# A change to a kernel

A Trainium2 kernel in raw Bass. Each change is traced through the code before it is run; then its result is given, and at the end why.

## The inputs

The reference program's inputs, by name, type and shape:

~~~text
x: float32 [6250, 256]
src: int32 [200000]
dst: int32 [200000]
edge_attr_128: float32 [200000, 128]
node_vec1: float32 [6250, 1]
node_vec1_n2: float32 [6250, 1]
L0_gnn_z_in: float32 [512, 256]
L0_gnn_z_out: float32 [512, 256]
L0_gnn_W_cent: float32 [1, 256]
L0_gnn_b_cent: float32 [256]
L0_gnn_W_vor: float32 [1, 256]
L0_gnn_b_vor: float32 [256]
L0_gnn_W_sum: float32 [128, 256]
L0_gnn_b_sum: float32 [256]
L0_ffn_router_w: float32 [8, 256]
L0_ffn_w1: float32 [8, 256, 256]
L0_ffn_b1: float32 [8, 256]
L0_ffn_w2: float32 [8, 256, 256]
L0_ffn_b2: float32 [8, 256]
L1_gnn_Wq: float32 [256, 256]
L1_gnn_bq: float32 [256]
L1_gnn_Wk: float32 [256, 256]
L1_gnn_bk: float32 [256]
L1_gnn_Wv: float32 [256, 256]
L1_gnn_bv: float32 [256]
L1_gnn_Wo: float32 [256, 256]
L1_gnn_bo: float32 [256]
L1_ffn_Wr: float32 [256, 8]
L1_ffn_br: float32 [8]
L1_ffn_W1: float32 [8, 256, 512]
L1_ffn_b1: float32 [8, 512]
L1_ffn_W2: float32 [8, 512, 256]
L1_ffn_b2: float32 [8, 256]
L1_ffn_gamma: float32 [256]
L1_ffn_beta: float32 [256]
~~~

## The kernel

This version passes the check below. Parts that the changes do not touch are left out, as marked.

~~~python
from contextlib import ExitStack
import concourse.bass as bass
from concourse import mybir
F32 = mybir.dt.float32
BF16 = mybir.dt.bfloat16
I32 = mybir.dt.int32
U32 = mybir.dt.uint32
ALU = mybir.AluOpType
ACT = mybir.ActivationFunctionType
AX = mybir.AxisListType
P = 128
N = 6250
E = 200000
D = 256
FE = 128
NB = -(-N // P)
LASTP = N - (NB - 1) * P
CB = 7
NC = NB // CB
CN = CB * P
HEADS = 8
HD = D // HEADS
HW = HD + 1
KW = D + HEADS * HW
SW = HEADS * HW + HEADS
# ... lines 26 to 30 left out
LP = 125
EC = E // LP
KC = 2048
KEYS = P * KC
NODE0 = 1000
SPARE = NB * P
PADBIT = 13
DUMMY = ((SPARE + NODE0) << 18) | (1 << PADBIT)
GB = 8
L1 = 1568
LH = L1 // 2
KH = KC // 2
B1 = L1 // GB
RING1 = 4
RING_OH = 12
PLACES = P * L1
SUMROWS = PLACES + P + 1
S = 4
L2 = 1712
RP = L2 // S
ROWS = P * RP
RB = 4
SB = RB * S
B2 = RP // RB
# ... lines 55 to 57 left out
STROWS = ROWS + P + 1
QROWS = ROWS + NB * P
PADS = 3
class Steps:
    def __init__(self, eng, sem):
        self.eng, self.sem, self.n = eng, sem, 0
# ... lines 64 to 68 left out
    def then(self, ins):
        self.add(ins)
        self.wait()
# ... lines 72 to 76 left out
def allocate(nc, ctx):
# ... lines 78 to 80 left out
    m.sem = lambda name: ctx.enter_context(nc.semaphore(name))
    m.sort_sems = [m.sem(name) for name in ("sort_steps", "sort_turned", "sort_halves")]
    m.bank = [ctx.enter_context(nc.psum_tensor(f"bank{k}", [P, 512], F32)) for k in range(8)]
# ... lines 84 to 88 left out
    m.flip = sb("flip", [P, 8])
    m.trash1 = sb("trash1", [P, 1])
    m.trash2 = sb("trash2", [P, 1])
    m.outdeg = sb("outdeg", [P, NB])
    m.has = sb("has", [P, NB])
    m.lastpos = sb("lastpos", [P, 2, NB], I32)
    m.hashalf = sb("hashalf", [P, 2, NB])
    m.lastrow = sb("lastrow", [P, NB], I32)
    m.firstrow = sb("firstrow", [P, NB], I32)
    m.zidx = sb("zidx", [P, 2, NB], I32)
    m.idx2 = sb("idx2", [P, L2], I32)
    m.padneg = sb("padneg", [P, L2])
# ... lines 101 to 103 left out
    m.q0idx = sb("q0idx", [P, 1], I32)
    m.big = sb("big", [P, 46400])
    return m
def cut(region, at, *dims, dt=None):
# ... lines 108 to 113 left out
    if dt is not None:
        v = v.bitcast(dt)
    names = "abcd"[:len(dims)]
    if len(dims) > 1:
# ... lines 118 to 127 stand in the diff
        self.done = self.base + self.final
        self.turn_done = self.turn0 + 7 * 2 * self.banks
        self.half_done = self.half0 + 7 * (self.banks + self.banks // 2)
    def flipped(self, j):
        return 1 + self.in_rows + sum(2 + self.bits + i for i in range(j)) + 1
    def turned(self, j):
        return self.flipped(j) + 1 + j
    def buf(self, n):
# ... lines 136 to 143 stand in the diff
    each = 2.5 * plan.width / KC
    def halves(x, d):
        return x.rearrange("p (g two d) -> p g two d", two=2, d=d)
    def step(d, mirrored):
        src, dst = halves(plan.buf(n), d), halves(plan.buf(n + 1), d)
        dve.wait_ge(s_step, plan.base + n)
        if mirrored:
            v.tensor_tensor(dst[:, :, 0, :], src[:, :, 0, :], src[:, :, 1, ::-1], ALU.min)
            v.tensor_tensor(dst[:, :, 1, :], src[:, :, 1, :], src[:, :, 0, ::-1], ALU.max).then_inc(s_step, 1)
# ... lines 153 to 159 stand in the diff
        d = 1 << (k - 1)
        step(d, d > 1)
        n += 1
        yield each
        while d > 1:
            d //= 2
            step(d, False)
            n += 1
# ... lines 168 to 174 stand in the diff
        d = 1 << j
        to = plan.buf(n + 1)
        for b in range(nb):
# ... lines 178 to 183 stand in the diff
        ins.then_inc(s_step, 1)
        n += 1
        yield 2 * each
        while d > 1:
            d //= 2
            step(d, False)
            n += 1
            yield each
        assert n == plan.turned(j)
# ... lines 193 to 198 stand in the diff
        ins.then_inc(s_step, 1)
        n += 1
        yield 2 * each
        d = pairs // 2
        while d >= 1:
            step(d, False)
            n += 1
            yield each
# ... lines 207 to 213 stand in the diff
        for b in range(plan.banks):
            for q in range(4 * b, 4 * b + 4):
                tr = pe.transpose(bank[b][:, (q % 4) * P:(q % 4 + 1) * P], x[:, q * P:(q + 1) * P], m.ident[:, :])
            tr.then_inc(s_turn, 1)
        x = plan.buf(plan.turned(j))
        pe.wait_ge(s_step, plan.base + plan.turned(j))
        for b in plan.order():
# ... lines 221 to 228 stand in the diff
            act.wait_ge(s_turn, plan.turn0 + 2 * nb * j + b + 1)
            upper = bank[b][:, :].rearrange("p (g two d) -> p g two d", two=2, d=d)[:, :, 1, :]
            nc.scalar.activation(half[:, b * 256:(b + 1) * 256].rearrange("p (g d) -> p g d", d=d), upper,
                                 ACT.Copy).then_inc(s_half, 1)
        for b in range(nb // 2):
            act.wait_ge(s_turn, plan.turn0 + 2 * nb * j + nb + 2 * b + 2)
            nc.scalar.activation(half[:, b * 512:(b + 1) * 512], bank[b + nb // 2][:, :], ACT.Copy).then_inc(s_half, 1)
def layout_first(m):
# ... lines 237 to 240 left out
    z.half, at = cut(m.big, at, 1024)
    z.src, at = cut(m.big, at, EC, dt=I32)
    z.dst, at = cut(m.big, at, EC, dt=I32)
    z.eid, at = cut(m.big, at, EC, dt=I32)
    z.t1, at = cut(m.big, at, LH + 1, dt=I32)
    z.idx1, at = cut(m.big, at, L1, dt=I32)
    z.goes1, at = cut(m.big, at, L1)
    z.last1, at = cut(m.big, at, 2, 3)
    z.prev1, at = cut(m.big, at, 1, dt=I32)
    z.pint, at = cut(m.big, at, 1, dt=I32)
    z.bits, at = cut(m.big, at, 8, dt=I32)
    z.rows, at = cut(m.big, at, RING1, GB, FE)
    z.zeros, at = cut(m.big, at, 1024)
    z.iota_jt, at = cut(m.big, at, P, GB, dt=BF16)
    z.zb, at = cut(m.big, at, P, dt=BF16)
    z.nlo, at = cut(m.big, at, EC, dt=BF16)
    z.nhi, at = cut(m.big, at, EC, dt=BF16)
# ... lines 258 to 265 left out
    z.saved, at = cut(m.big, at, FE)
# ... lines 267 to 269 left out
    z.nrow_i, at = cut(m.big, at, P, dt=I32)
    z.ends, at = cut(m.big, at, 3)
    z.offs, at = cut(m.big, at, 3)
    z.table, at = cut(m.big, at, 3, P, dt=I32)
    z.trash, at = cut(m.big, at, 2, P, dt=I32)
    z.node, at = cut(m.big, at, NB)
    z.turned, at = cut(m.big, at, 7, 64)
    z.tmp, at = cut(m.big, at, 2, NB)
    z.padk, at = cut(m.big, at, NB, dt=I32)
    z.t2, at = cut(m.big, at, L2 + 1, dt=I32)
    z.prev2, at = cut(m.big, at, 1, dt=I32)
    z.rown, at = cut(m.big, at, RP)
    z.rowi, at = cut(m.big, at, RP, dt=I32)
    z.tails = []
    for _half in range(2):
        q, at = tail_layout(m, at, FE)
# ... lines 286 to 288 left out
def onehot_layout(m, at):
    q = Mem()
    q.lo, at = cut(m.big, at, P, GB, dt=BF16)
    q.hi, at = cut(m.big, at, 64, GB, dt=BF16)
    return q, at
def make_keys(v, st, z, h, part):
    xi, yi = z.x[:, 0:KH].bitcast(I32), z.y[:, 0:KH].bitcast(I32)
# ... lines 296 to 299 left out
def read_places(v, st, z, h):
    own = slice(h * LH, (h + 1) * LH)
    st.then(v.tensor_scalar(z.idx1[:, own], z.t1[:, 0:LH], (1 << 18) - 1, None, ALU.bitwise_and))
    st.then(v.tensor_scalar(z.t1, z.t1, 18, None, ALU.logical_shift_right))
    st.add(v.tensor_tensor(z.goes1[:, h * LH + 1:(h + 1) * LH], z.t1[:, 1:LH], z.t1[:, 0:LH - 1], ALU.is_equal))
    st.then(v.tensor_scalar(z.prev1, z.prev1, 18, None, ALU.logical_shift_right))
    st.add(v.tensor_scalar(z.last1[:, h, 0:2], z.t1[:, LH - 1:LH + 1], float(-NODE0), None, ALU.add))
    st.then(v.tensor_scalar(z.last1[:, h, 2:3], z.prev1, float(-NODE0), None, ALU.add))
def load_places(q, t, z, h, s_loaded):
    at = h * P * KH
# ... lines 310 to 322 stand in the diff
    s_keys, s_t1 = sem("keys1_stored"), sem("keys1_loaded")
    with nc.Block() as block:
        @block.gpsimd
        def _(pool):
            st = Steps(pool, s_pc)
            st.add(pool.iota(z.eid, [[1, EC]], base=0, channel_multiplier=EC))
# ... lines 329 to 338 left out
            st.add(pool.iota(m.trash1[:, :], [[0, 1]], base=PLACES, channel_multiplier=1,
                             allow_small_or_imprecise_dtypes=True))
            st.add(pool.iota(m.trash2[:, :], [[0, 1]], base=ROWS, channel_multiplier=1,
                             allow_small_or_imprecise_dtypes=True))
            st.add(pool.iota(z.node, [[P, NB]], base=0, channel_multiplier=1, allow_small_or_imprecise_dtypes=True))
            st.add(pool.memset(z.zeros, 0.0))
            st.add(pool.memset(z.zb, 0.0))
            st.add(pool.memset(f.nodes, 0.0))
            st.add(pool.memset(z.trash[:, 0, :], PLACES + P))
            st.add(pool.memset(z.trash[:, 1, :], ROWS + P))
            st.wait()
            for k in range(GB):
# ... lines 351 to 353 left out
        def _(sp):
# ... lines 355 to 358 left out
            sp.wait_ge(s_step, plan.done)
            sp.dma_start(t["keys1"][0:P * KH].rearrange("(p k) -> p k", p=P),
                         plan.buf(plan.final).bitcast(I32)).then_inc(s_keys, 16)
            sp.wait_ge(s_keys, 16)
            load_places(sp, t, z, 0, s_t1)
            sp.wait_ge(s_in2, 16)
        @block.vector
        def _(dve):
# ... lines 367 to 371 left out
            st.add(v.memset(z.x[:, 0:KH].bitcast(I32), DUMMY))
            dve.wait_ge(s_pc, 2)
            for j in range(8):
                st.add(v.tensor_scalar(z.bits[:, j:j + 1], z.pint, j, 1, ALU.logical_shift_right, ALU.bitwise_and))
            st.wait()
            st.then(v.tensor_copy(m.flip[:, :], z.bits))
            st.then(v.tensor_scalar(m.flip[:, :], m.flip[:, :], -2.0, 1.0, ALU.mult, ALU.add))
            st.then(v.tensor_copy(z.half[:, 0:8], m.flip[:, :]))
            st.add(v.tensor_tensor(m.flip[:, 0:7], z.half[:, 0:7], z.half[:, 1:8], ALU.mult))
# ... lines 381 to 387 stand in the diff
        @block.tensor
        def _(pe):
            pe.wait_ge(s_cst, 1)
# ... lines 391 to 397 stand in the diff
    q = Tail()
    q.cont, at = cut(m.big, at, 1)
    q.same, at = cut(m.big, at, 1)
    q.rep, at = cut(m.big, at, 1)
    q.look, at = cut(m.big, at, 1, dt=I32)
    q.row_i, at = cut(m.big, at, 1, dt=I32)
    q.row_f, at = cut(m.big, at, 1)
    q.to, at = cut(m.big, at, 1)
    q.to_i, at = cut(m.big, at, 1, dt=I32)
# ... lines 407 to 409 left out
def tail_groups(dve, v, st, q, last, bank, s_need, s_turned, s_look, done=0):
# ... lines 411 to 414 left out
    st.then(v.scalar_tensor_tensor(out=q.rep, in0=q.same, scalar=0.5, in1=q.cont, op0=ALU.is_lt, op1=ALU.mult))
# ... lines 416 to 419 left out
def tail_places(dve, v, st, q, trash):
    st.then(v.tensor_copy(q.row_f, q.row_i))
    st.then(v.tensor_scalar(q.row_f, q.row_f, trash, None, ALU.subtract))
    st.then(v.tensor_tensor(q.row_f, q.row_f, q.rep, ALU.mult))
    st.then(v.tensor_tensor(q.to, q.row_f, trash, ALU.add))
# ... lines 425 to 431 stand in the diff
    s_oh, s_ohfree, s_hist = sem("count_onehots_ready"), sem("count_onehots_free"), sem("counts_ready")
    s_pre, s_offs, s_turn5 = sem("prefix_ends"), sem("prefix_offsets"), sem("prefix_turned")
    s_tab, s_tabst = sem("tables_ready"), sem("tables_stored")
# ... lines 435 to 445 stand in the diff
            for b in range(B1):
                r = b % RING1
                if b == B1 // 2:
                    pool.wait_ge(s_late, 1)
                if b >= RING1:
                    pool.wait_ge(s_st[r], 16 * (b // RING1))
                    pool.wait_ge(s_scan, GB * (b - RING1 + 1))
                for k in range(GB):
                    c = b * GB + k
                    pool.indirect_dma_start(out=z.rows[:, r, k, :], out_offset=None, in_=w["edge_attr_128"][:, :],
                                            in_offset=bass.IndirectOffsetOnAxis(ap=z.idx1[:, c:c + 1], axis=0)
                                            ).then_inc(s_g[r], 16)
            pool.wait_ge(s_tabst, 96)
            for h, q in enumerate(z.tails):
                pool.wait_ge(s_look, h + 1)
                pool.indirect_dma_start(out=q.row_i, out_offset=None, in_=t["lastpos"][h][:, :],
                                        in_offset=bass.IndirectOffsetOnAxis(ap=q.look, axis=0)).then_inc(s_found, 16)
            pool.wait_ge(s_found, 32)
            for r in range(RING1):
                pool.wait_ge(s_st[r], 16 * (B1 // RING1))
            pool.wait_ge(s_trash, 32)
            for q in z.tails:
                pool.indirect_dma_start(out=q.main, out_offset=None, in_=t["sums"][:, :],
                                        in_offset=bass.IndirectOffsetOnAxis(ap=q.row_i, axis=0)).then_inc(s_main, 16)
            pool.wait_ge(s_fix, 2)
            for h, q in enumerate(z.tails):
                pool.indirect_dma_start(out=t["sums"][:, :], out_offset=bass.IndirectOffsetOnAxis(ap=q.to_i, axis=0),
                                        in_=q.main, in_offset=None).then_inc(s_fixed, 16)
# ... lines 474 to 496 stand in the diff
            yield 0.2
            dve.wait_ge(s_lt1, 32)
            read_places(v, st, z, 1)
            v.memset(z.goes1[:, LH:LH + 1], 0.0).then_inc(s_late, 1)
            yield 4.0
            for k, index in enumerate((z.src, z.dst)):
                as_int = z.half.bitcast(I32)
                for lo in range(0, EC, 800):
# ... lines 505 to 511 left out
                for b in range(HB):
                    u = k * HB + b
                    r, col = u % RING_OH, slice(b * GB, (b + 1) * GB)
                    if u >= RING_OH:
                        dve.wait_ge(s_ohfree, u - RING_OH + 1)
                    v.tensor_tensor(z.onehots[r].lo, z.iota_jt, z.nlo[:, col].unsqueeze(1).to_broadcast([P, P, GB]), ALU.is_equal)
                    v.tensor_tensor(z.onehots[r].hi, z.iota_jt[:, 0:64, :], z.nhi[:, col].unsqueeze(1).to_broadcast([P, 64, GB]),
                                    ALU.is_equal).then_inc(s_oh, 1)
                    yield 1.9
            dve.wait_ge(s_ohfree, 2 * HB)
            dve.wait_ge(s_hist, 1)
            for k, counts in enumerate((bank[4][:, 0:64], bank[4][:, 64:128], bank[5][:, 0:64])):
# ... lines 524 to 529 left out
            for k in range(2):
                st.add(v.tensor_tensor_scan(z.cum[0:64, k], z.hist[0:64, k], z.zeros[0:64, 0:P], 0.0, ALU.add, ALU.add))
# ... lines 532 to 534 left out
            st.then(v.tensor_tensor_scan(z.cum[0:64, 2], z.nrow[0:64, :], z.zeros[0:64, 0:P], 0.0, ALU.add, ALU.add))
# ... lines 536 to 543 left out
            st.then(v.tensor_scalar(z.table[0:64], z.cum[0:64], -1.0, 0.0, ALU.add, ALU.max))
            v.tensor_scalar(z.table[0:64, 1], z.table[0:64, 1], float(P * LH), None, ALU.add).then_inc(s_tab, 1)
# ... lines 546 to 549 left out
            ind, cumr, rows = (z.turned[:, k, 0:NB] for k in (2, 5, 6))
            deg, cum = m.outdeg[:, :], z.turned[:, 3, 0:NB]
            pad, gap = z.tmp[:, 0, :], z.tmp[:, 1, :]
            st.add(v.tensor_tensor(deg, z.turned[:, 0, 0:NB], z.turned[:, 1, 0:NB], ALU.add))
            st.add(v.tensor_scalar(m.hashalf[:, :, :], z.turned[:, 0:2, 0:NB], 1.0, None, ALU.min))
            st.then(v.tensor_scalar(z.turned[:, 3:5, 0:NB], z.turned[:, 3:5, 0:NB], -1.0, 0.0, ALU.add, ALU.max))
            st.add(v.tensor_scalar(m.lastpos[:, 0, :], z.turned[:, 3, 0:NB], 0.0, None, ALU.add))
            st.add(v.tensor_scalar(m.lastpos[:, 1, :], z.turned[:, 4, 0:NB], float(P * LH), None, ALU.add))
            st.add(v.tensor_scalar(m.has[:, :], deg, 1.0, None, ALU.min))
            st.add(v.tensor_scalar(m.lastrow[:, :], cumr, -1.0, 0.0, ALU.add, ALU.max))
            st.add(v.tensor_scalar(m.zidx[:, 0, :], ind, float(DEG), None, ALU.min))
            st.add(v.tensor_scalar(m.zidx[:, 1, :], deg, float(DEG), None, ALU.min))
            st.add(v.scalar_tensor_tensor(out=pad, in0=rows, scalar=float(S), in1=deg, op0=ALU.mult, op1=ALU.subtract))
            st.then(v.tensor_tensor(cumr, cumr, rows, ALU.subtract))
            yield 2.5
            st.then(v.scalar_tensor_tensor(out=gap, in0=z.node, scalar=float(ROWS), in1=cumr, op0=ALU.add, op1=ALU.subtract))
            st.then(v.scalar_tensor_tensor(out=rows, in0=rows, scalar=0.5, in1=gap, op0=ALU.is_lt, op1=ALU.mult))
            st.then(v.tensor_tensor(m.firstrow[:, :], cumr, rows, ALU.add))
            st.then(v.tensor_scalar(gap, z.node, float(-SPARE), None, ALU.add))
            yield 1.0
            xi, yi = z.x.bitcast(I32), z.y.bitcast(I32)
            st.then(v.memset(xi, DUMMY))
            yield 1.5
            for lo in range(0, EC, 800):
# ... lines 574 to 577 left out
                st.then(v.tensor_tensor(xi[0:LP, part], yi[0:LP, part], z.dst[0:LP, part], ALU.bitwise_or))
                yield 1.2
            for k in range(PADS):
                st.then(v.scalar_tensor_tensor(out=cum, in0=pad, scalar=float(k) + 0.5, in1=gap, op0=ALU.is_gt, op1=ALU.mult))
                st.then(v.tensor_scalar(z.padk, cum, float(SPARE + NODE0), None, ALU.add))
# ... lines 583 to 589 stand in the diff
            yield 0.2
            dve.wait_ge(s_t2, 32)
            st.add(v.tensor_scalar(z.rowi, z.t2[:, 0:L2:S], 18, None, ALU.logical_shift_right))
            st.then(v.tensor_scalar(m.idx2[:, :], z.t2[:, 0:L2], (1 << PADBIT) - 1, None, ALU.bitwise_and))
            yield 1.5
# ... lines 595 to 598 left out
            st.add(v.tensor_scalar(m.q0idx[:, :], z.rown[:, 0:1], float(-NODE0), float(SPARE - 1), ALU.add, ALU.min))
            st.then(v.tensor_scalar(z.rowi[:, 0:1], z.t2[:, L2:L2 + 1], 18, None, ALU.logical_shift_right))
            st.add(v.tensor_scalar(m.last2[:, 1:2], z.rowi[:, 0:1], float(-NODE0), None, ALU.add))
            st.add(v.tensor_scalar(m.reset[:, :], m.goes[:, :], 1.0, BIG, ALU.subtract, ALU.mult))
            st.then(v.tensor_scalar(z.prev2, z.prev2, 18, None, ALU.logical_shift_right))
            st.add(v.tensor_scalar(m.last2[:, 2:3], z.prev2, float(-NODE0), None, ALU.add))
            yield 2.5
            st.then(v.tensor_scalar(z.t2[:, 0:L2], z.t2[:, 0:L2], PADBIT, 1, ALU.logical_shift_right, ALU.bitwise_and))
            yield 1.0
            st.then(v.tensor_scalar(m.padneg[:, :], z.t2[:, 0:L2], -BIG, None, ALU.mult))
            yield 1.0
            for h, q in enumerate(z.tails):
                tail_groups(dve, v, st, q, z.last1[:, h], bank[6], s_need, s_turned, s_look, h)
            v.tensor_copy(q.same, q.cont).then_inc(s_eq, 1)
            yield 3.0
        @block.vector
        def _(dve):
            v = nc.vector
# ... lines 617 to 622 stand in the diff
                    if cost is None:
                        return until
                    spent += cost
                return spent
            spent = spend(8.0, spent)
            for b in range(B1):
                r = b % RING1
# ... lines 630 to 642 stand in the diff
                pass
            dve.wait_ge(s_found, 32)
            for q in z.tails:
                tail_places(dve, v, st, q, m.trash1[:, :])
            dve.wait_ge(s_prod, 1)
            dve.wait_ge(s_main, 32)
            for h, q in enumerate(z.tails):
                v.tensor_tensor(q.main, q.main, bank[7][:, h * P:(h + 1) * P], ALU.add).then_inc(s_fix, 1)
        @block.tensor
        def _(pe):
            sort_tensor(pe, m, late, s_step, s_turn)
            for k in range(2):
                pe.matmul(bank[4 + k][:, :P], lhsT=z.zb, rhs=z.zb, start=True, stop=True, skip_group_check=True)
            for u in range(2 * HB):
                r, k = u % RING_OH, u // HB
                later = 64 * (u * 2 // HB) if k == 0 else 0
                pe.wait_ge(s_oh, u + 1)
                for j in range(GB):
# ... lines 661 to 663 left out
            pe.wait_ge(s_ohfree, 2 * HB)
# ... lines 665 to 673 left out
            for k, x in enumerate((z.cum[0:64, 0], z.cum[0:64, 1], z.cum[0:64, 2], z.nrow[0:64, :])):
                tr = pe.transpose(bank[7][:, k * 64:(k + 1) * 64], x, m.ident[0:64, 0:64])
            tr.then_inc(s_turn5, 1)
            sort_tensor(pe, m, plan, s_step, s_turn)
            for h, q in enumerate(z.tails):
# ... lines 679 to 710 stand in the diff
    for b in range(CB):
        st.add(v.bn_stats(stats[:, b, :], x[:, b, :]))
    st.wait()
    st.add(v.tensor_copy(rstd[:, 0, 0:1], stats[:, 0, 0:1]))
# ... lines 715 to 722 left out
class Banks:
    def __init__(self, banks):
        self.banks, self.n = banks, 0
    def next(self):
        self.n += 1
        return self.banks[(self.n - 1) % len(self.banks)]
def node_inputs(m):
# ... lines 730 to 740 left out
    f.nodes, at = cut(m.big, at, 2, NB)
# ... lines 742 to 745 left out
NODE_WORDS = 2 * 2 * NE * D + 6 * D + D + 4 * NE + 6 * D + 3 * D + 2 * NB + CB * D
def load_node_inputs(act, f, w):
    for k in range(2):
        put(act.dma_start(f.w1[:, k], w["L0_ffn_w1"].rearrange("e (k p) f -> p k e f", p=P)[:, k]), f.loaded)
        put(act.dma_start(f.w2[:, k], w["L0_ffn_w2"].rearrange("e (k p) f -> p k e f", p=P)[:, k]), f.loaded)
    loads = [
        (f.wqkv[:, :, 0], w["L1_gnn_Wq"].rearrange("(k p) f -> p k f", p=P)),
        (f.wqkv[:, :, 1], w["L1_gnn_Wk"].rearrange("(k p) f -> p k f", p=P)),
        (f.wqkv[:, :, 2], w["L1_gnn_Wv"].rearrange("(k p) f -> p k f", p=P)),
        (f.wsum, w["L0_gnn_W_sum"]),
        (f.rowc[:, 0], w["L0_gnn_W_cent"].to_broadcast([P, D])),
        (f.rowc[:, 1], w["L0_gnn_b_cent"].unsqueeze(0).to_broadcast([P, D])),
        (f.rowc[:, 2], w["L0_gnn_W_vor"].to_broadcast([P, D])),
        (f.rowc[:, 3], w["L0_gnn_b_vor"].unsqueeze(0).to_broadcast([P, D])),
        (f.rowc[:, 4], w["L0_gnn_b_sum"].unsqueeze(0).to_broadcast([P, D])),
        (f.rowc[:, 5], w["L1_gnn_bq"].unsqueeze(0).to_broadcast([P, D])),
        (f.bkv[:, 0:D], w["L1_gnn_bk"].unsqueeze(0).to_broadcast([P, D])),
        (f.bkv[:, D:2 * D], w["L1_gnn_bv"].unsqueeze(0).to_broadcast([P, D])),
        (f.b2[0:NE, :], w["L0_ffn_b2"]),
    ]
    for dst, src in loads:
        put(act.dma_start(dst, src), f.loaded)
    for e in range(NE):
        put(act.dma_start(f.b1[:, 2 * e:2 * e + 2], w["L0_ffn_b1"][e, :].rearrange("(k p) -> p k", p=P),
                          allow_slow_non_contiguous=True), f.loaded)
    for k in range(2):
        put(act.dma_start(f.router[:, k, :], w["L0_ffn_router_w"][:, k * P:(k + 1) * P].rearrange("e p -> p e"),
                          allow_slow_non_contiguous=True), f.loaded)
    for k, name in enumerate(("node_vec1_n2", "node_vec1")):
        put(act.dma_start(f.nodes[:, k, 0:NB - 1], w[name][0:(NB - 1) * P, :].rearrange("(b p) o -> p (b o)", p=P),
                          allow_slow_non_contiguous=True), f.loaded)
        put(act.dma_start(f.nodes[0:LASTP, k, NB - 1:NB], w[name][(NB - 1) * P:N, :]), f.loaded)
    put(act.dma_start(f.x0, w["x"][0:CN, :].rearrange("(b p) d -> p b d", p=P)), f.s_x[0])
def node_stage(nc, m, t, w, f):
    sem = m.sem
# ... lines 781 to 788 left out
    sg, at = cut(m.big, at, 2, CB, FE)
# ... lines 790 to 825 left out
    with nc.Block() as block:
# ... lines 827 to 853 left out
        def _(pool):
            def gather(c):
                for h in range(2):
                    for b in range(CB):
                        col = slice(c * CB + b, c * CB + b + 1)
                        pool.indirect_dma_start(out=sg[:, h, b, :], out_offset=None, in_=t["sums"][:, :],
                                                in_offset=bass.IndirectOffsetOnAxis(ap=m.lastpos[:, h, col], axis=0)
                                                ).then_inc(s["node_rows_gathered"], 16)
                for k, (table, z) in enumerate(((w["L0_gnn_z_in"], zin), (w["L0_gnn_z_out"], zout))):
                    for b in range(CB):
                        col = slice(c * CB + b, c * CB + b + 1)
                        pool.indirect_dma_start(out=z[:, b, :], out_offset=None, in_=table[:, :],
                                                in_offset=bass.IndirectOffsetOnAxis(ap=m.zidx[:, k, col], axis=0)
                                                ).then_inc(s["node_rows_gathered"], 16)
            def scatter(c):
                pool.wait_ge(s["kv_ready"], c + 1)
                for b in range(CB):
                    col = slice(c * CB + b, c * CB + b + 1)
                    pool.indirect_dma_start(out=t["qrow"][:, :], out_offset=bass.IndirectOffsetOnAxis(
# ... lines 873 to 883 left out
        def _(dve):
# ... lines 885 to 916 left out
            def mask_sums(c):
                dve.wait_ge(s["node_rows_gathered"], (c + 1) * 4 * CB * 16)
                for h in range(2):
                    st.add(v.tensor_tensor(sg[:, h], sg[:, h], m.hashalf[:, h, c * CB:(c + 1) * CB].unsqueeze(2).to_broadcast([P, CB, FE]),
# ... lines 921 to 969 left out
            def combine(c):
                own = comb[:, c % 2]
# ... lines 972 to 975 left out
                st.add(v.tensor_tensor(own, m.iota[:, None, 0:NE].to_broadcast([P, CB, NE]),
# ... lines 977 to 979 left out
                st.add(v.tensor_tensor(own, own, wts[:, 2].unsqueeze(2).to_broadcast([P, CB, NE]), ALU.mult))
                st.then(v.tensor_tensor(comb2, comb2, wts[:, 1].unsqueeze(2).to_broadcast([P, CB, NE]), ALU.mult))
                v.tensor_tensor(own, own, comb2, ALU.add).then_inc(s["combine_ready"], 1)
# ... lines 983 to 1025 left out
            for c in range(NC):
                before, after = c > 0, c + 1 < NC
                if before:
# ... lines 1029 to 1035 left out
                if before:
# ... lines 1037 to 1043 left out
                if before:
# ... lines 1045 to 1048 left out
                if before:
# ... lines 1050 to 1054 left out
                if before:
# ... lines 1056 to 1059 left out
                if before:
# ... lines 1061 to 1064 left out
                if before:
# ... lines 1066 to 1069 left out
                if before:
# ... lines 1071 to 1077 left out
        def _(pe):
# ... lines 1079 to 1178 left out
            for c in range(NC):
                before, after = c > 0, c + 1 < NC
# ... lines 1181 to 1184 left out
                if before:
                    turn_late(c - 1, (0, 1))
                if after:
                    sums = turn_sums(c + 1)
                expert(c, 1, ready)
                ready, coming = coming, hidden(c, 3)
                if before:
                    late = turn_late(c - 1, (2, 3))
                if after:
                    project_sums(sums)
                if before:
                    pe.wait_ge(s_ar, late)
# ... lines 1197 to 1199 left out
                if before:
# ... lines 1201 to 1204 left out
                if before:
# ... lines 1206 to 1210 left out
                if before:
# ... lines 1212 to 1216 left out
                if before:
# ... lines 1218 to 1222 left out
                if before:
# ... lines 1224 to 1232 left out
        def _(act):
# ... lines 1234 to 1242 left out
            def copy_turned(into, js):
                for j in js:
                    bank = filled()
                    n = len(pairs(j)) * P
                    a(into[:, :, 2 * j * P:2 * j * P + n], bank[:, :].rearrange("p (k n) -> p k n", k=2)[:, :, 0:n],
                      ACT.Copy).then_inc(s_ar, 1)
            def copy_sums():
                a(sgT[:, 0:512], filled()[:, :], ACT.Copy).then_inc(s_ar, 1)
                a(sgT[:, 512:CN], filled()[:, 0:CN - 512], ACT.Copy).then_inc(s_ar, 1)
            def copy_combine():
                a(combT[0:NE, 0:512], filled()[0:NE, :], ACT.Copy).then_inc(s_ar, 1)
                a(combT[0:NE, 512:CN], filled()[0:NE, 0:CN - 512], ACT.Copy).then_inc(s_ar, 1)
# ... lines 1255 to 1276 left out
            for c in range(NC):
                before, after = c > 0, c + 1 < NC
                gelu(1)
                if before:
# ... lines 1281 to 1284 left out
                if before:
# ... lines 1286 to 1289 left out
                if before:
# ... lines 1291 to 1308 left out
def attention(nc, m, t):
    sem, bank = m.sem, m.bank
# ... lines 1311 to 1316 left out
    breaks, at = cut(m.big, at, B2, HEADS, RB + 1, dt=BF16)
    links, at = cut(m.big, at, B2, HEADS, RB + 1, dt=BF16)
# ... lines 1319 to 1331 left out
    s_st = [sem(f"states_stored{r}") for r in range(RING2)]
# ... lines 1333 to 1354 left out
    end = state[:, (B2 - 1) % RING2, RB - 1, :]
    with nc.Block() as block:
        @block.gpsimd
        def _(pool):
            pool.indirect_dma_start(out=q0, out_offset=None, in_=t["qlin"][:, :],
                                    in_offset=bass.IndirectOffsetOnAxis(ap=m.q0idx[:, :], axis=0)).then_inc(s_q0, 16)
            for b in range(B2):
                r = b % RINGK
                for k in range(SB):
# ... lines 1364 to 1366 left out
                    pool.indirect_dma_start(out=kv[:, r, k, :], out_offset=None, in_=t["kv"][:, :],
                                            in_offset=bass.IndirectOffsetOnAxis(ap=m.idx2[:, c:c + 1], axis=0)
                                            ).then_inc(s_g[r], 16)
            pool.wait_ge(s_look, 1)
            pool.indirect_dma_start(out=q.row_i, out_offset=None, in_=t["lastrow"][:, :],
                                    in_offset=bass.IndirectOffsetOnAxis(ap=q.look, axis=0)).then_inc(s_found, 16)
            pool.wait_ge(s_found, 16)
            for r in range(RING2):
                pool.wait_ge(s_st[r], 16 * len(range(r, B2, RING2)))
            pool.indirect_dma_start(out=q.main, out_offset=None, in_=t["st"][:, :],
                                    in_offset=bass.IndirectOffsetOnAxis(ap=q.row_i, axis=0)).then_inc(s_main, 16)
            pool.wait_ge(s_fix, 1)
            pool.indirect_dma_start(out=t["st"][:, :], out_offset=bass.IndirectOffsetOnAxis(ap=q.to_i, axis=0),
# ... lines 1380 to 1382 left out
        def _(sp):
            q_from = t["qrow"][0:ROWS, :].rearrange("(p k) d -> p k d", p=P)
            st_to = t["st"][0:ROWS, :].rearrange("(p k) d -> p k d", p=P)
# ... lines 1386 to 1389 left out
            for b in range(B2):
                if b + RING2 < B2:
# ... lines 1392 to 1395 left out
                sp.dma_start(st_to[:, b * RB:(b + 1) * RB, :], state[:, b % RING2]).then_inc(s_st[b % RING2], 16)
        @block.vector
        def _(dve):
# ... lines 1399 to 1404 left out
            resets = m.reset[:, :].rearrange("p (b r) -> p b r", r=RB).unsqueeze(2).to_broadcast([P, B2, HEADS, RB])
# ... lines 1406 to 1415 left out
            def update(b):
                r = b % RING2
                dve.wait_ge(s_decay, b + 1)
                for i in range(RB):
                    own = state[:, r, i, 0:HEADS * HW]
                    dve.wait_ge(s_sum, b * RB + i + 1)
                    if i == 0:
                        if b >= RING2:
                            dve.wait_ge(s_st[r], 16 * (b // RING2))
                        up.then(v.tensor_tensor(own, tmp, weighted(i), ALU.add))
                        continue
                    ins = v.scalar_tensor_tensor(out=own, in0=state[:, r, i - 1, 0:HEADS * HW], scalar=m.goes[:, b * RB + i:b * RB + i + 1],
# ... lines 1428 to 1443 left out
            for b in range(B2):
# ... lines 1445 to 1453 left out
                own = score[:, h]
                sc.then(v.tensor_reduce(own, keys.rearrange("p c (h d) -> p c h d", d=HD), AX.X, ALU.add))
                sc.then(v.tensor_tensor(own, own, m.padneg[:, b * SB:(b + 1) * SB].unsqueeze(2).to_broadcast([P, SB, HEADS]), ALU.add))
                slots = own.rearrange("p (r j) h -> p r j h", j=S)
# ... lines 1458 to 1469 left out
                if b + 1 < B2:
# ... lines 1471 to 1478 left out
            update(B2 - 1)
# ... lines 1480 to 1486 left out
            mine = settled[:, (B2 - 1) % 2, :, RB]
# ... lines 1488 to 1497 left out
            own = q.main[:, 0:HEADS * HW]
            st.then(v.tensor_tensor(heads(own), heads(own), wtail[:, 1].unsqueeze(2).to_broadcast([P, HEADS, HW]), ALU.mult))
            dve.wait_ge(s_tprod, 1)
            v.tensor_tensor(own, own, bank[4][:, 0:HEADS * HW], ALU.add).then_inc(s_fix, 1)
        @block.tensor
        def _(pe):
# ... lines 1504 to 1507 left out
            for b in range(B2):
# ... lines 1509 to 1518 left out
            pe.wait_ge(s_upd, B2)
            for h in range(HEADS):
                tr = pe.transpose(bank[2 + h // 4][:, (h % 4) * P:(h % 4 + 1) * P],
                                  settled[:, (B2 - 1) % 2, h, RB:RB + 1].to_broadcast([P, P]), m.ident[:, :])
# ... lines 1523 to 1526 left out
        def _(act):
            a = nc.scalar.activation
            for b in range(B2):
# ... lines 1530 to 1535 left out
                if b >= RING2:
                    act.wait_ge(s_st[r], 16 * (b // RING2))
                a(state[:, r, :, HEADS * HW:SW], maxima(b, 1, RB), ACT.Copy).then_inc(s_peak, 1)
                if b + 1 < B2:
                    a(fresh[:, :, 0], settled[:, h, :, RB], ACT.Copy).then_inc(s_first, 1)
                before = state[:, (b - 1) % RING2, RB - 1, :]
# ... lines 1542 to 1546 left out
                for k in range(HEADS):
                    ins = a(tmp[:, k * HW:(k + 1) * HW], before[:, k * HW:(k + 1) * HW], ACT.Copy, scale=alpha[:, h, k:k + 1])
# ... lines 1549 to 1551 left out
def output_stage(nc, m, t, w, out):
    sem, bank = m.sem, m.bank
    x3, at = cut(m.big, 0, NC, CB, D)
    tT_all, at = cut(m.big, at, NC, 2, CN)
    rows, at = cut(m.big, at, 2, CB, SW)
# ... lines 1557 to 1569 left out
    sums, at = cut(m.big, at, 2, 2 * NC)
# ... lines 1571 to 1584 left out
    with nc.Block() as block:
        @block.gpsimd
        def _(pool):
            for c in range(NC):
                if c >= 2:
                    pool.wait_ge(s["attended"], c - 1)
                for b in range(CB):
                    col = slice(c * CB + b, c * CB + b + 1)
                    pool.indirect_dma_start(out=rows[:, c % 2, b, :], out_offset=None, in_=t["st"][:, :],
# ... lines 1594 to 1608 left out
        def _(dve):
# ... lines 1610 to 1613 left out
            def attended(c):
                own = rows[:, c % 2, :, 0:HEADS * HW].rearrange("p b (h w) -> p b h w", w=HW)
# ... lines 1616 to 1700 left out
        def _(act):
# ... lines 1702 to 1707 left out
            def copy_attended(c):
                for k in range(2):
                    for lo, hi in quads:
                        a(aT[:, k, lo * P:hi * P], filled()[:, 0:(hi - lo) * P], ACT.Copy).then_inc(s_ar, 1)
            def copy_tokens(c):
                for k in range(2):
                    for i, (lo, hi) in enumerate(quads):
# ... lines 1715 to 1718 left out
                        a(tT_all[:, c, k, lo * P:lo * P + n], bk[:, 0:n], ACT.Copy,
                          accum_out=sums[:, k, 2 * c + i:2 * c + i + 1]).then_inc(s_ar, 1)
# ... lines 1721 to 1789 left out
    with nc.Block() as block:
        @block.sync
        def _(sp):
            for e in range(2):
# ... lines 1794 to 1798 left out
                sp.dma_start(b1[:, e], w["L1_ffn_b1"][bass.ds(x, 1), :].rearrange("o (k p) -> p (o k)", p=P),
                             allow_slow_non_contiguous=True).then_inc(s["expert_weights"], 16)
                sp.dma_start(b2[0:1, e], w["L1_ffn_b2"][bass.ds(x, 1), :]).then_inc(s["expert_weights"], 16)
            for dst, name in ((gamma, "L1_ffn_gamma"), (beta, "L1_ffn_beta")):
                sp.dma_start(dst, w[name].unsqueeze(0).to_broadcast([P, D])).then_inc(s["expert_weights"], 16)
            for c in range(NC - 1):
                sp.wait_ge(s["y_ready"], c + 1)
                sp.dma_start(out[bass.ds(c * CN, CN), :].rearrange("(b p) d -> p b d", p=P), y).then_inc(s["y_stored"], 16)
# ... lines 1807 to 1946 left out
~~~

## The check

Each version is built for the chip and then run in the instruction-level simulator with its race detector on. The run must end, and the outputs must be finite and agree with the reference within bounds. A version can fail by a data race, a semaphore race, a deadlock, NaN or inf, wrong values, a read of memory that it has not written, or a refusal by the build. The simulator fills memory that was never written with NaN and refuses most reads of bytes that still belong to an earlier tile.

## Change 1, to the kernel above

~~~diff
--- before.py
+++ after.py
@@ -118,10 +118,11 @@
         v = v.rearrange(f"p ({' '.join(names)}) -> p {' '.join(names)}", **{n: d for n, d in zip(names, dims)})
     return v, at + words
 class SortPlan:
-    def __init__(self, bufs, bits, before=None):
+    def __init__(self, bufs, bits, places, before=None):
         self.bits, self.width = bits, 1 << bits
         self.base, self.turn0, self.half0 = (before.done, before.turn_done, before.half_done) if before else (0, 0, 0)
         self.bufs = [x[:, 0:self.width] for x in bufs]
+        self.places = places
         self.banks = self.width // 512
         self.in_rows = bits * (bits + 1) // 2
         self.final = 1 + self.in_rows + sum(2 + bits + j for j in range(7))
@@ -136,8 +137,8 @@
         return self.bufs[n % 2]
     def order(self):
         return [b + h for b in range(self.banks // 2) for h in (0, self.banks // 2)]
-def sort_vector(dve, v, m, plan, half, s_step, s_half):
-    bank = m.bank
+def sort_vector(dve, v, plan, flip, half, s_step, s_turn, s_half, copies):
+    bank = plan.places
     n = 0
     pairs, nb = plan.width // 2, plan.banks
     halves_per_level = nb + nb // 2
@@ -153,7 +154,7 @@
         else:
             v.tensor_tensor(dst[:, :, 0, :], src[:, :, 0, :], src[:, :, 1, :], ALU.min)
             v.tensor_tensor(dst[:, :, 1, :], src[:, :, 0, :], src[:, :, 1, :], ALU.max).then_inc(s_step, 1)
-    v.tensor_scalar(plan.buf(1), plan.buf(0), m.flip[:, 7:8], None, ALU.mult).then_inc(s_step, 1)
+    v.tensor_scalar(plan.buf(1), plan.buf(0), flip[:, 7:8], None, ALU.mult).then_inc(s_step, 1)
     n = 1
     yield each / 2
     for k in range(1, plan.bits + 1):
@@ -168,7 +169,7 @@
             yield each
     for j in range(7):
         dve.wait_ge(s_step, plan.base + n)
-        v.tensor_scalar(plan.buf(n + 1), plan.buf(n), m.flip[:, j:j + 1], None, ALU.mult).then_inc(s_step, 1)
+        v.tensor_scalar(plan.buf(n + 1), plan.buf(n), flip[:, j:j + 1], None, ALU.mult).then_inc(s_step, 1)
         n += 1
         assert n == plan.flipped(j)
         yield each / 2
@@ -178,6 +179,9 @@
             here = halves(bank[b][:, :], d)
             there = halves(to[:, b * 512:(b + 1) * 512], d)
             other = half[:, b * 256:(b + 1) * 256].rearrange("p (g d) -> p g d", d=d)
+            if copies:
+                dve.wait_ge(s_turn, plan.turn0 + 2 * nb * j + b + 1)
+                v.tensor_copy(other, here[:, :, 1, :]).then_inc(s_half, 1)
             dve.wait_ge(s_half, plan.half0 + halves_per_level * j + b + 1)
             v.tensor_tensor(there[:, :, 0, :], here[:, :, 0, :], other, ALU.min)
             ins = v.tensor_tensor(there[:, :, 1, :], here[:, :, 0, :], other, ALU.max)
@@ -193,6 +197,9 @@
         to = plan.buf(n + 1)
         for b in range(nb // 2):
             other = half[:, b * 512:(b + 1) * 512]
+            if copies:
+                dve.wait_ge(s_turn, plan.turn0 + 2 * nb * j + nb + 2 * b + 2)
+                v.tensor_copy(other, bank[b + nb // 2][:, :]).then_inc(s_half, 1)
             dve.wait_ge(s_half, plan.half0 + halves_per_level * j + nb + b + 1)
             v.tensor_tensor(to[:, b * 512:(b + 1) * 512], bank[b][:, :], other, ALU.min)
             ins = v.tensor_tensor(to[:, pairs + b * 512:pairs + (b + 1) * 512], bank[b][:, :], other, ALU.max)
@@ -207,7 +214,7 @@
             d //= 2
     assert n == plan.final
 def sort_tensor(pe, m, plan, s_step, s_turn):
-    bank = m.bank
+    bank = plan.places
     for j in range(7):
         x = plan.buf(plan.flipped(j))
         pe.wait_ge(s_step, plan.base + plan.flipped(j))
@@ -221,8 +228,8 @@
             for q in range(4 * b, 4 * b + 4):
                 tr = pe.transpose(bank[b][:, (q % 4) * P:(q % 4 + 1) * P], x[:, q * P:(q + 1) * P], m.ident[:, :])
             tr.then_inc(s_turn, 1)
-def sort_scalar(act, nc, m, plan, half, s_turn, s_half):
-    bank, nb = m.bank, plan.banks
+def sort_scalar(act, nc, plan, half, s_turn, s_half):
+    bank, nb = plan.places, plan.banks
     for j in range(7):
         d = 1 << j
         for b in range(nb):
@@ -310,13 +317,13 @@
     q.dma_start(z.t1, bass.AP(tensor=t["keys1"].tensor, offset=at, ap=[[LH, P], [1, LH + 1]])).then_inc(s_loaded, 16)
     q.dma_start(z.prev1[1:P, :], bass.AP(tensor=t["keys1"].tensor, offset=at + LH - 1, ap=[[LH, P - 1], [1, 1]]),
                 allow_slow_non_contiguous=True).then_inc(s_loaded, 16)
-def sort_plans(z):
-    early = SortPlan((z.x, z.y), 10)
-    late = SortPlan((z.x, z.y), 10, early)
-    return early, late, SortPlan((z.x, z.y), 11, late)
+def sort_plans(z, bank):
+    early = SortPlan((z.x, z.y), 10, bank[0:2])
+    late = SortPlan((z.x, z.y), 10, bank[0:2], early)
+    return early, late, SortPlan((z.x, z.y), 11, bank[0:2] + bank[4:6], late)
 def sort_edges_by_source(nc, m, t, w, z, f):
     sem = m.sem
-    plan, _late, _all = sort_plans(z)
+    plan, _late, _all = sort_plans(z, m.bank)
     s_pc, s_cst = sem("const_steps"), sem("consts_ready")
     s_set, s_in, s_in2, s_dve = sem("index_tiles_set"), sem("sources_loaded"), sem("destinations_loaded"), sem("key_steps")
     s_step, s_turn, s_half = m.sort_sems
@@ -381,7 +388,7 @@
             st.add(v.tensor_copy(m.flip[:, 7:8], z.half[:, 0:1]))
             dve.wait_ge(s_in, 16)
             make_keys(v, st, z, 0, slice(0, EC // 2))
-            for _cost in sort_vector(dve, v, m, plan, z.half, s_step, s_half):
+            for _cost in sort_vector(dve, v, plan, m.flip, z.half, s_step, s_turn, s_half, False):
                 pass
             dve.wait_ge(s_t1, 32)
             read_places(v, st, z, 0)
@@ -391,7 +398,7 @@
             sort_tensor(pe, m, plan, s_step, s_turn)
         @block.scalar
         def _(act):
-            sort_scalar(act, nc, m, plan, z.half, s_turn, s_half)
+            sort_scalar(act, nc, plan, z.half, s_turn, s_half)
 class Tail:
     pass
 def tail_layout(m, at, width):
@@ -425,7 +432,7 @@
     st.then(v.tensor_copy(q.to_i, q.to))
 def attribute_sums(nc, m, t, w, z, f):
     sem, bank = m.sem, m.bank
-    _early, late, plan = sort_plans(z)
+    _early, late, plan = sort_plans(z, m.bank)
     s_g = [sem(f"attributes_gathered{r}") for r in range(RING1)]
     s_st = [sem(f"sums_stored{r}") for r in range(RING1)]
     s_scan, s_dve = sem("sum_steps"), sem("shadow_steps")
@@ -435,11 +442,12 @@
     s_step, s_turn, s_half = m.sort_sems
     s_key, s_keys, s_t2 = sem("keys2_ready"), sem("keys2_stored"), sem("keys2_loaded")
     s_zero, s_trash = sem("query_rows_zeroed"), sem("spare_rows_zeroed")
+    s_copied = sem("sums_copied")
     s_lkey, s_lkeys, s_lt1, s_late = sem("late_keys_ready"), sem("late_keys_stored"), sem("late_keys_loaded"), sem("late_places_ready")
     s_need, s_turned, s_look = sem("tail_nodes_ready"), sem("tail_nodes_turned"), sem("tail_look_ready")
     s_found, s_eq, s_prod = sem("tail_rows_found"), sem("tail_groups_ready"), sem("tail_products")
     s_main, s_fix, s_fixed = sem("tail_rows_loaded"), sem("tail_rows_ready"), sem("tail_rows_stored")
-    HB = EC // GB
+    HB, GH = EC // GB, GB // 2
     with nc.Block() as block:
         @block.gpsimd
         def _(pool):
@@ -474,23 +482,31 @@
                 pool.wait_ge(s_fixed, 16 * (h + 1))
         @block.sync
         def _(sp):
-            into = t["sums"][0:PLACES, :].rearrange("(h p k) f -> p h k f", h=2, p=P)
-            qz = t["qrow"][0:ROWS, :].rearrange("(p k) d -> p (k d)", p=P)
             sp.dma_start(t["sums"][PLACES:SUMROWS, :].rearrange("(p k) f -> p (k f)", p=43), z.zeros[0:43, 0:3 * FE]).then_inc(s_trash, 16)
             sp.dma_start(t["st"][ROWS:STROWS, :].rearrange("(p k) f -> p (k f)", p=43), z.zeros[0:43, 0:3 * SW]).then_inc(s_trash, 16)
-            for b in range(B1):
-                sp.wait_ge(s_scan, GB * (b + 1) - 1)
-                c = b * GB % LH
-                sp.dma_start(into[:, b * GB // LH, c:c + GB, :], z.rows[:, b % RING1]).then_inc(s_st[b % RING1], 16)
-                if b < B2:
-                    sp.dma_start(qz[:, b * 1024:(b + 1) * 1024], z.zeros).then_inc(s_zero, 16)
-            sp.wait_ge(s_zero, 16 * B2)
+            load_node_inputs(sp, f, w)
+            sp.wait_ge(s_lkey, 1)
+            sp.dma_start(t["keys1"][P * KH:2 * P * KH].rearrange("(p k) -> p k", p=P),
+                         late.buf(late.final).bitcast(I32)).then_inc(s_lkeys, 16)
+            sp.wait_ge(s_lkeys, 16)
+            load_places(sp, t, z, 1, s_lt1)
+            sp.wait_ge(s_tab, 1)
+            for k, table in enumerate((t["lastpos"][0], t["lastpos"][1], t["lastrow"])):
+                sp.dma_start(table[0:SPARE, :].rearrange("(b p) o -> b (p o)", p=P), z.table[0:NB, k]).then_inc(s_tabst, 16)
+                sp.dma_start(table[SPARE:SPARE + P, :].rearrange("(b p) o -> b (p o)", p=P), z.trash[0:1, k // 2]).then_inc(s_tabst, 16)
+            sp.wait_ge(s_key, 1)
+            sp.dma_start(t["keys2"].rearrange("(p k) -> p k", p=P), plan.buf(plan.final).bitcast(I32)).then_inc(s_keys, 16)
+            sp.wait_ge(s_keys, 16)
+            sp.dma_start(z.t2, bass.AP(tensor=t["keys2"].tensor, offset=0, ap=[[L2, P], [1, L2 + 1]])).then_inc(s_t2, 16)
+            sp.dma_start(z.prev2[1:P, :], bass.AP(tensor=t["keys2"].tensor, offset=L2 - 1, ap=[[L2, P - 1], [1, 1]]),
+                         allow_slow_non_contiguous=True).then_inc(s_t2, 16)
+            sp.wait_ge(s_tabst, 96)
             sp.wait_ge(s_trash, 32)
         def shadow(dve, v, st):
             st.then(v.memset(z.x[:, 0:KH].bitcast(I32), DUMMY))
             make_keys(v, st, z, 1, slice(EC // 2, EC))
             yield 4.0
-            for cost in sort_vector(dve, v, m, late, z.half, s_step, s_half):
+            for cost in sort_vector(dve, v, late, m.flip, z.half, s_step, s_turn, s_half, True):
                 yield cost
             dve.wait_ge(s_step, late.done)
             v.memset(z.prev1, 0).then_inc(s_lkey, 1)
@@ -583,7 +599,7 @@
                 st.then(v.tensor_scalar(xi[:, EC + k * NB:EC + (k + 1) * NB], z.padk, 18, 1 << PADBIT,
                                         ALU.logical_shift_left, ALU.bitwise_or))
                 yield 0.9
-            for cost in sort_vector(dve, v, m, plan, z.half, s_step, s_half):
+            for cost in sort_vector(dve, v, plan, m.flip, z.half, s_step, s_turn, s_half, True):
                 yield cost
             dve.wait_ge(s_step, plan.done)
             v.memset(z.prev2, 0).then_inc(s_key, 1)
@@ -617,6 +633,8 @@
             scan, st = Steps(dve, s_scan), Steps(dve, s_dve)
             work = shadow(dve, v, st)
             spent = 0.0
+            def sum_of(k):
+                return bank[2 + k // GH][:, (k % GH) * FE:(k % GH + 1) * FE]
             def spend(until, spent):
                 while spent < until:
                     cost = next(work, None)
@@ -630,13 +648,15 @@
                 dve.wait_ge(s_g[r], 16 * GB * (b // RING1 + 1))
                 for k in range(GB):
                     c = b * GB + k
-                    if c == 0:
+                    if b and k % GH == 0:
+                        dve.wait_ge(s_copied, 2 * (b - 1) + k // GH + 1)
+                    own = sum_of(k)
+                    if c == LH:
+                        st.then(v.tensor_copy(z.saved, sum_of(GB - 1)))
+                    if c % LH == 0:
+                        scan.then(v.tensor_copy(own, z.rows[:, r, k, :]))
                         continue
-                    if c == LH:
-                        scan.then(v.tensor_copy(z.saved, z.rows[:, (r - 1) % RING1, GB - 1, :]))
-                        continue
-                    before = z.rows[:, r, k - 1, :] if k else z.rows[:, (r - 1) % RING1, GB - 1, :]
-                    scan.then(v.scalar_tensor_tensor(out=z.rows[:, r, k, :], in0=before, scalar=z.goes1[:, c:c + 1],
+                    scan.then(v.scalar_tensor_tensor(out=own, in0=sum_of((k - 1) % GB), scalar=z.goes1[:, c:c + 1],
                                                      in1=z.rows[:, r, k, :], op0=ALU.mult, op1=ALU.add))
                 spent = spend(8.0 + 8.6 * (b + 1), spent)
             for _cost in work:
@@ -679,32 +699,26 @@
                 pe.wait_ge(s_need, h + 1)
                 pe.transpose(bank[6][:, 0:P], q.eq, m.ident[:, :]).then_inc(s_turned, 1)
             pe.wait_ge(s_eq, 1)
-            pe.wait_ge(s_scan, GB * B1 - 1)
+            pe.wait_ge(s_copied, 2 * B1)
             ends = (z.saved, z.rows[:, (B1 - 1) % RING1, GB - 1, :])
             for h, q in enumerate(z.tails):
                 mm = pe.matmul(bank[7][:, h * P:(h + 1) * P], lhsT=q.eq, rhs=ends[h], start=True, stop=True, skip_group_check=True)
             mm.then_inc(s_prod, 1)
         @block.scalar
         def _(act):
-            load_node_inputs(act, f, w)
-            sort_scalar(act, nc, m, late, z.half, s_turn, s_half)
-            act.wait_ge(s_lkey, 1)
-            act.dma_start(t["keys1"][P * KH:2 * P * KH].rearrange("(p k) -> p k", p=P),
-                          late.buf(late.final).bitcast(I32)).then_inc(s_lkeys, 16)
-            act.wait_ge(s_lkeys, 16)
-            load_places(act, t, z, 1, s_lt1)
-            act.wait_ge(s_tab, 1)
-            for k, table in enumerate((t["lastpos"][0], t["lastpos"][1], t["lastrow"])):
-                act.dma_start(table[0:SPARE, :].rearrange("(b p) o -> b (p o)", p=P), z.table[0:NB, k]).then_inc(s_tabst, 16)
-                act.dma_start(table[SPARE:SPARE + P, :].rearrange("(b p) o -> b (p o)", p=P), z.trash[0:1, k // 2]).then_inc(s_tabst, 16)
-            sort_scalar(act, nc, m, plan, z.half, s_turn, s_half)
-            act.wait_ge(s_key, 1)
-            act.dma_start(t["keys2"].rearrange("(p k) -> p k", p=P), plan.buf(plan.final).bitcast(I32)).then_inc(s_keys, 16)
-            act.wait_ge(s_keys, 16)
-            act.dma_start(z.t2, bass.AP(tensor=t["keys2"].tensor, offset=0, ap=[[L2, P], [1, L2 + 1]])).then_inc(s_t2, 16)
-            act.dma_start(z.prev2[1:P, :], bass.AP(tensor=t["keys2"].tensor, offset=L2 - 1, ap=[[L2, P - 1], [1, 1]]),
-                          allow_slow_non_contiguous=True).then_inc(s_t2, 16)
-            act.wait_ge(s_tabst, 96)
+            into = t["sums"][0:PLACES, :].rearrange("(h p k) f -> p h k f", h=2, p=P)
+            qz = t["qrow"][0:ROWS, :].rearrange("(p k) d -> p (k d)", p=P)
+            for b in range(B1):
+                r, c = b % RING1, b * GB % LH
+                for k in range(2):
+                    act.wait_ge(s_scan, GB * b + GH * (k + 1))
+                    nc.scalar.activation(z.rows[:, r, GH * k:GH * (k + 1), :].rearrange("p k f -> p (k f)"), m.bank[2 + k][:, :],
+                                         ACT.Copy).then_inc(s_copied, 1)
+                act.wait_ge(s_copied, 2 * b + 2)
+                act.dma_start(into[:, b * GB // LH, c:c + GB, :], z.rows[:, r]).then_inc(s_st[r], 16)
+                if b < B2:
+                    act.dma_start(qz[:, b * 1024:(b + 1) * 1024], z.zeros).then_inc(s_zero, 16)
+            act.wait_ge(s_zero, 16 * B2)
 def put(dma, sem, amount=16):
     dma.then_inc(sem, amount)
 def row_norm(dve, act_sem, back_sem, st, v, m, x, out, stats, mv, rstd, want_act, want_back):
~~~

### Trace

1. The hunks, in order.
- `SortPlan` takes `places`; `sort_vector`, `sort_tensor` and `sort_scalar` use `plan.places` as `bank`.
- `sort_vector` takes `flip`, `s_turn`, `copies`; `m.flip` becomes `flip`.
- Two `if copies:` blocks: VectorE waits on `s_turn`, copies PSUM into `half`, increments `s_half`.
- `sort_plans`: early and late use banks 0, 1; the last plan uses banks 0, 1, 4, 5.
- The early sort passes `False` and keeps `sort_scalar`.
- New `s_copied`, `GH = 4`.
- The sync block takes over the node input loads and the key and table DMAs.
- Both shadow sorts pass `True`.
- `sum_of(k)`: the running sums move into PSUM banks 2 and 3.
- TensorE's tail waits on `s_copied` in place of `s_scan`.
- ScalarE copies banks 2, 3 into `z.rows`, then stores sums and zeroes `qrow`.

2. Numbers. `B1 = 1568 // 8 = 196`, `LH = 784`, `RING1 = 4`, `B2 = 428 // 4 = 107`. `c == LH` falls at b = 98, k = 0. `sum_of(k)` is bank 2 for k = 0..3 and bank 3 for k = 4..7, 128 columns each, 512 fp32 per bank.

3. Operands. The scan step writes PSUM fp32, reads `in0` from PSUM, `in1` and the scalar from SBUF. The Trainium skill, PSUM — Partial Sum Buffer, allows VectorE one tensor input from PSUM and 4-byte writes, so this is legal. In the sort, `here` is PSUM and `other` SBUF: one PSUM input. The ScalarE copy reads [128, 512] and writes four rows of 128, contiguous in `z.rows`.

4. `s_scan` counts. Every c now increments once, c = 0 included, so after column c the value is c + 1. ScalarE waits for 8b + 4 (k = 3 done) and 8b + 8 (k = 7 done); the last is 1568. The pool's `wait_ge(s_scan, GB * (b - RING1 + 1))` at b = 4 is 8, batch 0 done. Its `s_st[r]` wait, 16 at b = 4, follows the store of batch 0, which follows `act.wait_ge(s_copied, 2)`. The ring slot is free before the gather refills it.

5. Does ScalarE overwrite `z.rows` that VectorE still reads? The copy for half 0 writes rows 0..3 after `s_scan` ≥ 8b + 4, when those rows have been read as `in1`. VectorE then reads rows 4..7 as `in1`: other bytes. Half 1 waits for 8b + 8. Ordered.

6. Does VectorE overwrite a bank before it is copied? At b ≥ 1, k = 0 it waits `s_copied` ≥ 2(b − 1) + 1, the bank 2 copy of batch b − 1; at k = 4 it waits 2(b − 1) + 2, the bank 3 copy. b = 1: 1 and 2. b = 195: 389 and 390. Writes are covered.

7. Are the reads of `sum_of((k - 1) % GB)` kept apart from ScalarE's copy? Run b = 0.
- k = 3 writes bank 2, columns 384..511, and `s_scan` becomes 4.
- ScalarE's `act.wait_ge(s_scan, GB * b + GH * (k + 1))` is met at 4; it reads `m.bank[2][:, :]`, all 128 partitions.
- VectorE goes on to k = 4. `if b and k % GH == 0` is false at b = 0, so no wait. It reads `in0=sum_of(3)`, bank 2, columns 384..511, all partitions.
- The same increment releases both engines. Nothing orders the two reads.

For b = 1, k = 4: the wait is `s_copied` ≥ 2, the bank 3 copy of batch 0. The bank 2 copy of batch 1 is increment 3 and is not awaited, yet `sum_of(3)` in bank 2 is read.

For b = 1, k = 0: the wait is `s_copied` ≥ 1. `in0=sum_of(7)` is bank 3, which ScalarE copies once `s_scan` reaches 8, as increment 2. Also unordered, though `spend` puts shadow work in between. At b = 98 the `z.saved` copy reads `sum_of(7)` under the same wait, 195, while the bank 3 copy of batch 97 is increment 196.

The same PSUM page states that two engines on one bank and quadrant at once raise `PSUM_COLLISION`, a ScalarE read against a VectorE read included, at the same or at different columns, and that colliding readers get wrong data. Here bank and quadrants coincide. This is a bank conflict, first at b = 0, k = 4, and in every batch.

8. The `copies` path, late plan: `nb = 2`, `halves_per_level = 3`, `turn0 = 28`, `half0 = 21`. At j = 0, b = 0 VectorE waits `s_turn` ≥ 29, copies, raises `s_half` to 22, waits for 21 + 0 + 0 + 1 = 22, which orders its own copy before the min and max. b = 1: 30 and 23. Second turn: `s_turn` ≥ 28 + 2 + 2 = 32, `s_half` ≥ 24. j = 6 ends at 21 + 21 = 42 = `half_done`. The waits equal those of `sort_scalar`. Only VectorE increments `s_half` in this block. The next write of `half` follows a wait on `s_step` for the step that read it.

9. The last plan: `nb = 4`, `turn0 = 56`, `half0 = 42`, `order()` gives 0, 2, 1, 3. For b = 0 the wait 56 + 4 + 2 = 62 covers places 0 and 2; b = 1 waits 64. Places 2, 3 are banks 4, 5, the histogram banks. TensorE's transposes wait on `s_step` ≥ `flipped(0)`, raised by VectorE after its histogram reads in lines 524 to 529 in queue order. Those lines and 536 to 549, with their waits, are left out, so that ordering is not settled here. No printed sort line touches banks 2, 3 any more.

10. Moved DMAs. The sync queue waits in the order `s_lkey`, `s_lkeys`, `s_tab`, `s_key`, `s_keys`, the order in which the shadow raises them. `load_node_inputs` only calls `dma_start`, with plain copies. The removed store loop took the `s_scan` and `s_zero` waits; both reappear on ScalarE, and `act.wait_ge(s_copied, 2 * b + 2)` orders copy before store.

11. A cycle? ScalarE waits only on `s_scan`, its own `s_copied` and `s_zero`. VectorE's `s_copied` waits name batch b − 1, already scanned. The pool waits `s_late` at b = 98; the shadow budget by then is 8 + 8.6 × 98 ≈ 851. The late sort costs at most about 55 × 1.25 + 7 × 25 ≈ 245, so `s_late` is raised earlier. No cycle in the printed lines.

12. Tail. `pe.wait_ge(s_copied, 2 * B1)` is 392, the last copy into `z.rows[:, 3, 7, :]`. `z.saved` is written under `st.then` at b = 98, and the later scans, hence copy 392, follow it. Values: `goes1[:, 0]` and `goes1[:, LH]` are not read, since `c % LH == 0` copies. At c = 0 no unwritten PSUM is read.

13. Weighing. Counts, operands and wait chains close. The one finding is step 7: VectorE's carry read of bank 2 at k = 4 and ScalarE's whole-bank copy are released by the same `s_scan` value, with the mirror case on bank 3 at k = 0. It stands in every batch and is met in batch 0, before any output. The doubt is whether the detector reports a read against a read. The forecast is a PSUM bank conflict, counted as a data race.

Verdict before the run: it fails with a data race (chance of passing: 17 in 100).

### Result

The version failed with a data race.

~~~text
PsumBankConflict: PSUM bank conflict (core 0): Activation READ(bank2) and the earlier DVE READ(bank2) both use PSUM bank 2, partitions 0-31, and nothing orders them: the earlier instruction is DVE instruction #370 and engine Activation is only synchronized with DVE instructions through #369.
Prior Instruction I-6025 : DVE TensorScalarPtr wait:S[sum_steps]>=4 out=[dt.float32@bank3_set:[[512, 128], [1, 128]]] in=[dt.float32@bank2_set+384:[[512, 128], [1, 128]], dt.float32@big_set+12277:[[46400, 128], [1, 1]], dt.float32@big_set+14369:[[46400, 128], [1, 128]]] op0=AluOpType.mult reverse0=False op1=AluOpType.add reverse1=False apply_transpose=False is_tensor_scalar_addr=False is_scalar_tensor_tensor=True is_tensor_tensor_scan=False negate_second_output=False  update:S[sum_steps]++1
Current Instruction I-16349 : ACT Activation wait:S[sum_steps]>=4 out=[dt.float32@big_set+13857:[[46400, 128], [1, 512]]] in=[dt.float32@bank2_set:[[512, 128], [1, 512]], 0, 1, 0] func=ActivationFunctionType.Copy  update:S[sums_copied]++1
~~~

## Trying a fix

Step 7 found this fault. The Activation read of bank2 in the message is the first ScalarE copy, released by `sum_steps` at 4. The earlier DVE read, #370, at `bank2_set+384` is the carry of k = 4, while ScalarE is synchronized only through #369. Each copy has to wait for one more scan column; the last has none.

~~~diff
--- before.py
+++ after.py
@@ -712,5 +712,5 @@
                 r, c = b % RING1, b * GB % LH
                 for k in range(2):
-                    act.wait_ge(s_scan, GB * b + GH * (k + 1))
+                    act.wait_ge(s_scan, min(GB * b + GH * (k + 1) + 1, GB * B1))
                     nc.scalar.activation(z.rows[:, r, GH * k:GH * (k + 1), :].rearrange("p k f -> p (k f)"), m.bank[2 + k][:, :],
                                          ACT.Copy).then_inc(s_copied, 1)
~~~

Copies now wait for 8b + 5 and 8b + 9, past the carry reads; 785 also follows the `z.saved` read. The cap of 1568 keeps the last wait reachable. Column 0 of the next batch needs only the earlier bank 2 copy and its gather, which needs the store three batches before the current one, so no cycle forms. The main risk is a second fault behind batch 0, in the sort with copies or the reused banks 4 and 5. Chance of passing: 76 in 100.

The patched version passed the check.

The run confirms that nothing else fails the check; the patched version was not run on a chip. The patch cures the fault. It gives up an overlap: the bank 3 copy can no longer start during the `spend` work after its batch, and the store waits too. "needs only" is false: the gather of batch 98 also waits for `pool.wait_ge(s_late, 1)`, which the shadow work raises after TensorE's transposes and the sync queue's loads. Neither of these waits on a ScalarE copy in the printed lines, so the forecast's conclusion stands.

## Why change 1 failed

The rule comes from the Trainium skill, PSUM — Partial Sum Buffer: two engines on one bank and quadrant at once collide, read against read included. By that page a chip raises `PSUM_COLLISION` and colliding readers mostly get wrong data, so a chip would be harmed if the two overlap (not run). Before the change the running sums lay in `z.rows`, in SBUF, where one engine's carry read and a store's read cannot meet in a PSUM bank.

The trace in hindsight. The forecast before the first run was right, and step 7 decided it. The result settles step 13's doubt: the detector reports read against read.

Step 8 holds: only VectorE increments `s_half` in the block of `attribute_sums`, and recounting confirms 22, 23, 24 and 42. Step 10 is false in "the order in which the shadow raises them": the shadow raises only `s_lkey`, `s_tab` and `s_key`, while `s_lkeys` and `s_keys` are raised by the sync queue's own DMAs. The verdict did not rest on it.

The mirror case, bank 3 at k = 0 and the `z.saved` read, is gone from the patched version too. Its wait 8b + 9 follows the next batch's carry read, and at b = 97 the awaited 785 is raised by the step for column 784, which `st.then` holds behind the `z.saved` read. Step 9 rested on left-out lines, which the patched version keeps unchanged; step 11's cost was an estimate.

To carry over. When one engine keeps a running value in PSUM and another copies a bank out, every access of the first engine to the bank and quadrants that the copy reads must be ordered before or after the copy, the next step's carry read included. A wait for the last write alone is not enough. Two reads of one bank and quadrant by different engines also collide when they overlap in time.
